# A change to a kernel

A Trainium2 kernel in raw Bass. Each change is traced through the code before it is run; then its result is given, and at the end why.

## The inputs

From the reference program:

~~~python
kernel_name = 'mk_decoder_postln_d2_seqx_r8_508bc6'
~~~

The reference program's inputs, by name, type and shape:

~~~text
x: float32 [8, 128, 256]
ctx_2048: float32 [8, 128, 256]
itok_BxS_0_1023: int32 [8, 128]
mask_BxSxS2_ff0: float32 [8, 128, 128]
L0_attn_Wq: float32 [256, 256]
L0_attn_Wk: float32 [256, 64]
L0_attn_Wv: float32 [256, 64]
L0_attn_Wo: float32 [256, 256]
L0_attn_bo: float32 [256]
L0_xattn_W_kvc: float32 [256, 64]
L0_xattn_W_dq: float32 [256, 96]
L0_xattn_W_uq: float32 [96, 2048]
L0_xattn_W_qr: float32 [96, 1024]
L0_xattn_W_uk: float32 [64, 2048]
L0_xattn_W_kr: float32 [64, 64]
L0_xattn_W_uv: float32 [64, 2048]
L0_xattn_W_o: float32 [2048, 256]
L0_ffn_w_gate: float32 [16, 256]
L0_ffn_wg: float32 [16, 256, 176]
L0_ffn_wu: float32 [16, 256, 176]
L0_ffn_wd: float32 [16, 176, 256]
L0_ffn_sg: float32 [256, 352]
L0_ffn_su: float32 [256, 352]
L0_ffn_sd: float32 [352, 256]
L1_attn_W_qkv: float32 [8192, 256]
L1_attn_W_z: float32 [4096, 256]
L1_attn_W_b: float32 [32, 256]
L1_attn_W_a: float32 [32, 256]
L1_attn_W_out: float32 [256, 4096]
L1_attn_conv_w: float32 [8192, 4]
L1_attn_dt_bias: float32 [32]
L1_attn_A_log: float32 [32]
L1_attn_norm_w: float32 [128]
L1_xattn_wq: float32 [256, 256]
L1_xattn_bq: float32 [256]
L1_xattn_wk: float32 [256, 256]
L1_xattn_bk: float32 [256]
L1_xattn_wv: float32 [256, 256]
L1_xattn_bv: float32 [256]
L1_xattn_wo: float32 [256, 256]
L1_xattn_bo: float32 [256]
L1_ffn_W_gate: float32 [16, 256]
L1_ffn_W_qkv: float32 [768, 256]
~~~

## The kernel

This version passes the check below. Parts that the changes do not touch are left out, as marked.

~~~python
from contextlib import ExitStack
import numpy as np
import concourse.bass as bass
from concourse import mybir
F32 = mybir.dt.float32
BF16 = mybir.dt.bfloat16
I32 = mybir.dt.int32
ALU = mybir.AluOpType
ACT = mybir.ActivationFunctionType
AX = mybir.AxisListType
B, S, D = 8, 128, 256
P = 128
DC = D // P
# ... lines 14 to 18 left out
def at(i, per, n):
    return i * per + n
# ... lines 21 to 34 left out
    def sb(self, name, shape, dt=F32):
        return self.ctx.enter_context(self.nc.sbuf_tensor(f"{self.tag}_{name}", shape, dt))
    def bank(self, name, dt=F32):
# ... lines 38 to 41 left out
def four(ap):
    return ap.rearrange("p (h n) -> p h n", h=4)
# ... lines 44 to 61 left out
    link(pool.affine_select(out=tile, in_=tile, compare_op=ALU.not_equal, fill=1.0, base=0,
                            pattern=[[-1, P]], channel_multiplier=1))
class Attention:
    def __init__(self, ph, name, width, banks, pbuf, ptbuf, stats, out, ident):
        self.width, self.out, self.ident = width, out, ident
        self.S, self.PT, self.O = banks
# ... lines 68 to 77 left out
    def on_tensor(self, pe, i, scores, values):
        w = self.width + 1
        for s in range(QUADS + 2):
            if s < QUADS:
                if s >= 1:
                    pe.wait_ge(self.shifted, at(i, QUADS, s))
                scores(s, self.S).then_inc(self.scores_ready, 1)
# ... lines 85 to 102 left out
    def on_scalar(self, act, i):
        for s in range(QUADS + 1):
            if s >= 1:
# ... lines 106 to 109 left out
                act.activation(self.pt[:, n % 2], four(self.PT[:, :]), ACT.Copy).then_inc(self.pt_copied, 1)
            if s < QUADS:
                act.wait_ge(self.shifted, at(i, QUADS, s + 1))
                act.activation(self.p[:, s % 2], self.p[:, s % 2], ACT.Exp).then_inc(self.exp_ready, 1)
            yield
    def on_vector(self, dve, i):
        w = self.width + 1
        for s in range(QUADS + 2):
            if s < QUADS:
# ... lines 119 to 124 left out
                dve.tensor_tensor(self.p[:, s % 2], four(self.S[:, :]), along(self.stats[:, 4 * s:4 * s + 4], P),
                                  ALU.subtract).then_inc(self.shifted, 1)
# ... lines 127 to 135 left out
class LayerNorm:
# ... lines 137 to 146 left out
    def on_vector(self, dve, i, out, x, y):
        link = Linked(dve, self.step, self.DVE_STEPS, i)
# ... lines 149 to 163 left out
        dve.tensor_scalar(out, self.r[:, :], col(5), self.rstd[:, 2:3], ALU.subtract, ALU.mult).then_inc(self.done, 1)
# ... lines 165 to 168 left out
LAT, QLAT, ROPE, XHD = 64, 96, 64, 128
LOOKBACK = 8
PAIRS = H // 2
class Layer0Lane:
    def __init__(self, nc, ctx, sems, n, ident):
        self.n = n
        ph = Phase(nc, f"a{n}", ctx, sems)
        sb = ph.sb
# ... lines 177 to 202 left out
        self.M, self.S, self.T, self.O = (ph.bank(k) for k in "MSTO")
        self.ln1, self.ln2 = LayerNorm(ph, "ln1"), LayerNorm(ph, "ln2")
        banks = (self.S, self.T, self.O)
# ... lines 206 to 208 left out
        self.x_loaded, self.ctx_loaded, self.x2_stored, self.x2_free = (
            ph.sem(k) for k in "x_loaded ctx_loaded x2_stored x2_free".split())
# ... lines 211 to 222 left out
def layer0_attention(nc, sems, d, x_src, x_dst):
    ctx = ExitStack()
    with ctx:
        ph = Phase(nc, "a", ctx, sems)
        sb, sem = ph.sb, ph.sem
# ... lines 228 to 241 left out
        factors_loaded, weights = sem("factors_loaded"), sem("weights")
        pool_step, consts = sem("pool_step"), sem("consts")
# ... lines 244 to 248 left out
        def _(sp):
            for k in factors:
                sp.dma_start(w[k][:], d[k]).then_inc(factors_loaded, 16)
            for k in shapes:
                if k not in factors:
                    sp.dma_start(w[k][:], d[k]).then_inc(weights, 16)
            for L in lanes:
                sp.dma_start(L.xt[:, :], batch(x_src, L.n)).then_inc(L.x_loaded, 16)
                sp.dma_start(L.ct[:, :], batch(d["ctx"], L.n)).then_inc(L.ctx_loaded, 16)
                sp.sem_inc(L.x2_free, 1)
            for i in range(0, B // LANES - 1):
# ... lines 260 to 262 left out
                for L in lanes:
                    sp.wait_ge(L.ln1.step, at(i, L.ln1.DVE_STEPS, 1))
                    sp.dma_start(L.xt[:, :], batch(x_src, (i + 1) * LANES + L.n)).then_inc(L.x_loaded, 16)
# ... lines 266 to 270 left out
        def _(pool):
# ... lines 272 to 288 left out
            pool.sem_inc(consts, 1)
            pool.wait_ge(weights, 16 * (len(shapes) - len(factors)))
# ... lines 291 to 301 left out
        def _(pe):
            pe.wait_ge(factors_loaded, 16 * len(factors))
            for h in range(H):
                bank, at0 = (lanes[0].M, lanes[1].M)[h // 8], (h % 8) * LAT
# ... lines 306 to 311 left out
            pe.wait_ge(weights, 16 * (len(shapes) - len(factors)))
            pe.wait_ge(consts, 1)
            pe.wait_ge(products_copied, 6)
            def start_batch(i, L):
                pe.wait_ge(L.x_loaded, at(i, 16, 16))
# ... lines 317 to 344 left out
            def lane_program(i, L, more):
# ... lines 346 to 400 left out
                for half, bank in enumerate((L.M, L.S)):
                    for n in range(4):
                        pair = 4 * half + n
# ... lines 404 to 407 left out
                for pair in range(PAIRS):
                    if pair % 4 == 0:
                        pe.wait_ge(L.latT_ready, at(i, 2, pair // 4 + 1))
# ... lines 411 to 420 left out
        def _(act):
            act.wait_ge(products_ready, 1)
            for k, bank in enumerate((lanes[0].M, lanes[1].M)):
                act.activation(wabs[:, 4 * k:4 * k + 4, :], four(bank[0:QLAT, :]), ACT.Copy).then_inc(products_copied, 1)
# ... lines 425 to 427 left out
            def start_batch(i, L):
                act.wait_ge(L.xcT_ps, i + 1)
                act.activation(L.xcT[:, :, :], four(L.M[:, :]), ACT.Copy).then_inc(L.xcT_ready, 1)
# ... lines 431 to 439 left out
            def lane_program(i, L, more):
# ... lines 441 to 461 left out
                for half, bank in enumerate((L.M, L.S)):
                    act.wait_ge(L.latT_ps, at(i, 2, half + 1))
                    act.activation(L.latT[:, 4 * half:4 * half + 4, :], four(bank[:, :]), ACT.Copy).then_inc(L.latT_ready, 1)
# ... lines 465 to 478 left out
        def _(dve):
            dve.wait_ge(weights, 16 * (len(shapes) - len(factors)))
            dve.wait_ge(consts, 1)
# ... lines 482 to 532 left out
def layout_layer0_attention(inp):
# ... lines 534 to 540 left out
    wqk = np.stack([plain, swap]).reshape(2, DC, P, 4, P).transpose(2, 0, 1, 3, 4)
# ... lines 542 to 569 left out
EXPERTS, TOP, INNER = 16, 4, 176
# ... lines 571 to 573 left out
HALF = B // 2
TOKENS = HALF * S
PARTS = 3
def layer0_experts(nc, sems, d, x_src, x_dst):
    ctx = ExitStack()
    with ctx:
        ph = Phase(nc, "b", ctx, sems)
        sb, sem = ph.sb, ph.sem
# ... lines 582 to 586 left out
        before = sb("before", [P, EXPERTS, EXPERTS])
# ... lines 588 to 596 left out
        parts = sb("parts", [P, HALF, P // EXPERTS, EXPERTS], BF16)
        partsT = sb("partsT", [P, TOKENS], BF16)
        zeros = sb("zeros", [P, TOKENS], BF16)
# ... lines 600 to 607 left out
        G, U, R, Y = (G0, G1), (U0, U1), (R0, R1), (Y0, Y1)
# ... lines 609 to 617 left out
        def _(sp):
            sp.dma_start(xt[:, :, :], x_src.rearrange("b p c -> p b c")).then_inc(s["x_loaded"], 16)
            sp.dma_start(wgate[:], d["wgate"]).then_inc(s["weights"], 16)
            for n, loaded in enumerate(group_loaded):
# ... lines 622 to 624 left out
                if n == 0:
                    sp.wait_ge(s["pool_step"], 6)
# ... lines 627 to 629 left out
            for i in range(0, 2):
                sp.wait_ge(s["xo_ready"], at(i, HALF, HALF))
                sp.dma_start(x_dst[bass.ds(i * HALF, HALF)].rearrange("b p c -> p b c"), xo[:, :, :]).then_inc(s["stored"], 16)
# ... lines 633 to 635 left out
        def _(pool):
# ... lines 637 to 649 left out
            pool.sem_inc(s["consts"], 1)
        @block.tensor
        def _(pe):
            pe.wait_ge(s["pool_step"], 2)
            pe.wait_ge(s["x_loaded"], 16)
            for h in range(2):
                for m in range(DC):
# ... lines 657 to 659 left out
                    last.then_inc(s["xT_ps"], 1)
            pe.wait_ge(s["weights"], 16)
# ... lines 662 to 667 left out
            pe.wait_ge(s["consts"], 1)
# ... lines 669 to 710 left out
        def _(act):
            for h in range(2):
                for m in range(DC):
                    act.wait_ge(s["xT_ps"], DC * h + m + 1)
# ... lines 715 to 718 left out
            for i in range(0, 2):
                act.wait_ge(s["route_step"], at(i, ROUTE, 2))
                act.activation(prob[:, 0], prob[:, 0], ACT.Exp).then_inc(s["exp_ready"], 1)
# ... lines 722 to 733 left out
                act.wait_ge(s["ln_step"], at(i, LN, LN - 1))
                act.activation(c[:, 6, :], c[:, 6, :], ACT.Sqrt).then_inc(s["rms_ready"], 1)
        @block.vector
        def _(dve):
            dve.wait_ge(s["consts"], 1)
            dve.wait_ge(s["logits_ready"], 1)
            dve.sem_inc(s["y_free"], 2)
            for i in range(0, 2):
# ... lines 742 to 761 left out
                dve.tensor_copy(parts[:, :, 2, :], route[:, 0]).then_inc(s["route_step"], 1)
# ... lines 763 to 776 left out
                for k in range(2):
                    dve.tensor_tensor(res[:, 2 * k:2 * k + 2, :], xt[:, bass.ds(i * HALF + 2 * k, 2), :],
                                      Y[k][:, :].rearrange("p (b n) -> p b n", b=2), ALU.add).then_inc(s["y_free"], 1)
# ... lines 780 to 802 left out
    return dict(wgate=inp["L0_ffn_w_gate"].T.reshape(DC, P, EXPERTS).transpose(1, 0, 2), wup=wup,
                wdown=down.reshape(ECH, P, D).transpose(1, 0, 2))
KEY_HEADS, VAL_HEADS, DK, TAPS = 16, 32, 128, 4
HB = 4
KB = HB // 2
ROUNDS = VAL_HEADS // HB
AHEAD = 3
ITEMS = HB * B
QK = 2 * KB
CHUNKS = QK + HB
# ... lines 813 to 816 left out
def layer1_delta_rule(nc, sems, d, x_src, x_dst):
    ctx = ExitStack()
    with ctx:
        ph = Phase(nc, "c", ctx, sems)
        sb, sem = ph.sb, ph.sem
        ident = sb("ident", [P, P])
        identb = sb("identb", [P, P], BF16)
        tri = sb("tri", [P, P])
# ... lines 825 to 827 left out
        wba = sb("wba", [P, DC, 2 * VAL_HEADS])
        bias = sb("bias", [P, 2, VAL_HEADS])
        normw = sb("normw", [P, 1])
        wqk = sb("wqk", [P, QK, DC * P])
        wv = sb("wv", [P, HB, DC * P])
        wcqk = sb("wcqk", [P, QK, TAPS])
        wcv = sb("wcv", [P, HB, TAPS])
        wz = sb("wz", [P, DC, HB * P])
        wout = sb("wout", [P, HB, D])
        acc = sb("acc", [P, B, D])
# ... lines 838 to 845 stand in the diff
        sq = sb("sq", [P, 2, B, S])
        root = sb("root", [P, KB, 2, B])
        nrm = sb("nrm", [P, 3, KB, 2, B])
        qinv = sb("qinv", [P, 2, KB, B])
        cj = sb("cj", [P, HB, B])
        V = sb("V", [P, HB, B, S])
        NP = sb("NP", [P, HB, B, 2, S])
        A = sb("A", [P, BL, BL])
        sm = A[:, :, :].rearrange("p a b -> p (a b)").rearrange("p (k b h) -> p k b h", k=4, b=B)
        T = sb("T", [P, BL, BL])
        T0 = sb("T0", [P, BL, BL], BF16)
# ... lines 857 to 862 stand in the diff
        yT = sb("yT", [P, 2, HB, S])
# ... lines 864 to 871 stand in the diff
            var_ready f_step y_scaled yT_ps yT_ready out_ps acc_step
            ln_step ln_log ln_rstd xo_ready stored""".split()
        s = {n: sem(n) for n in names}
        quads = [(h, q) for h in range(HB) for q in range(2)]
        units = [(h, 2 * u) for h in range(HB) for u in range(B // 2)]
        UNITS = len(units)
        flat = lambda ap: ap.rearrange("p a b -> p (a b)")
# ... lines 879 to 884 stand in the diff
            a, b = ((6, 7), (4, 5), (6, 4), (5, 6), (4, 5), (6, 7), (0, 1), (2, 3))[m]
            return banks[a], banks[b]
        def rr(t, h, q):
            return t[:, h, 4 * q:4 * q + 4]
        @block.sync
        def _(sp):
            for dst, k in ((wba, "wba"), (bias, "bias"), (normw, "normw")):
                sp.dma_start(dst[:], d[k]).then_inc(s["weights"], 16)
            sp.dma_start(acc[:, :, :], x_src.rearrange("b p c -> p b c")).then_inc(s["x_loaded"], 16)
            def load(dst, name, r, loaded):
                sp.dma_start(dst[:], d[name][bass.ds(r, 1)].rearrange("a p m n -> (a p) m n")).then_inc(s[loaded], 16)
            def load_qk(r):
                load(wqk, "wqk", r, "qk_loaded")
                load(wcqk, "wcqk", r, "qk_loaded")
            def load_v(r):
                load(wv, "wv", r, "v_loaded")
                load(wcv, "wcv", r, "v_loaded")
            def gather(i):
                for k in range(KB):
                    sp.wait_ge(s["NP_ready"], at(i, ITEMS, (k + 1) * HALF_ITEMS))
                    for r in range(NBL):
                        rows = slice(BL * r, BL * r + BL)
                        sp.dma_start(blocks[0, r, k * HALF_ITEMS:(k + 1) * HALF_ITEMS].rearrange("t j i -> j t i"),
                                     NP[rows, 2 * k:2 * k + 2, :, 0, rows].rearrange("p h b i -> p (h b) i")).then_inc(s["blocks_out"], 16)
                sp.wait_ge(s["blocks_out"], at(i, BLOCKS_OUT, BLOCKS_OUT))
                sp.dma_start(A[:, :, :], blocks[0].rearrange("r t j i -> (r t) j i")).then_inc(s["gathered"], 16)
# ... lines 911 to 916 stand in the diff
                sp.wait_ge(s["T_out"], at(i, 16, 16))
# ... lines 918 to 929 stand in the diff
            load_qk(1)
# ... lines 931 to 936 stand in the diff
                load(wz, "wz", i + 1, "z_loaded")
                sp.wait_ge(s["cv_ready"], at(i + 1, CHUNKS, QK))
                load_qk(i + 2)
                gather(i + 1)
                sp.wait_ge(s["out_ps"], at(i, B, B))
                load(wout, "wout", i + 1, "out_loaded")
            scatter(ROUNDS - 1)
            for b in range(B):
                sp.wait_ge(s["xo_ready"], b + 1)
                sp.dma_start(x_dst[bass.ds(b, 1)].rearrange("a p c -> p a c"), acc[:, bass.ds(b, 1), :]).then_inc(s["stored"], 16)
            sp.wait_ge(s["stored"], 16 * B)
        @block.gpsimd
        def _(pool):
            link = Linked(pool, s["pool_step"])
            fill_identity(pool, link, ident[:, :])
            link(pool.tensor_copy(identb[:, :], ident[:, :]))
            link(pool.memset(tri[:, :], 1.0))
            link(pool.affine_select(out=tri[:, :], in_=tri[:, :], compare_op=ALU.is_ge, fill=0.0, base=0,
# ... lines 955 to 959 left out
            link(pool.memset(T0[:, :, :], 0.0))
            link(pool.affine_select(out=T0[:, :, :], in_=T0[:, :, :], compare_op=ALU.not_equal, fill=1.0, base=0,
                                    pattern=[[1, BL], [-1, BL]], channel_multiplier=0))
# ... lines 963 to 968 stand in the diff
                    pool.wait_ge(s["C_ready"], at(i, 8, n + 1))
                    pool.tensor_tensor(rr(V, h, q), rr(Y, h, q), rr(Y, h, q), ALU.mult).then_inc(s["csq_ready"], 1)
            for i in range(0, ROUNDS):
                round_(i)
        @block.tensor
        def _(pe):
            pe.wait_ge(s["consts"], 1)
            pe.wait_ge(s["x_loaded"], 16)
            for b in range(B):
                bank = banks[b // 2]
# ... lines 979 to 981 left out
                last.then_inc(s["xT_ps"], 1)
            pe.wait_ge(s["weights"], 48)
            pe.wait_ge(s["xT_copied"], 4)
            for b in range(B):
                for c in range(DC):
# ... lines 987 to 993 stand in the diff
                    pe.wait_ge(s["qk_loaded"], at(r, 32, 32))
                if m == QK:
                    pe.wait_ge(s["v_loaded"], at(r, 32, 32))
                    pe.wait_ge(s["E_ready"], at(r, ITEMS, ITEMS))
                if m == QK + 1:
                    pe.wait_ge(s["NP_ready"], at(r, ITEMS, ITEMS))
                if m < 2 and not first:
                    used, per = (("z_ready", B), ("V_ready", 2 * HB))[m]
                    pe.wait_ge(s[used], at(r, per, 0))
                if 2 <= m < QK:
                    pe.wait_ge(s["pad_ready"], at(r, 2 * CHUNKS, 2 * m))
                for q in range(2):
                    for c in range(DC):
                        last = pe.matmul(four(pair[q][:, :]), w[:, c * P:(c + 1) * P], xT[:, c, 4 * q:4 * q + 4, :],
                                         start=c == 0, stop=c == DC - 1)
                last.then_inc(s["proj_ready"], 1)
            def norms(r, m):
                if m == 0:
                    pe.wait_ge(s["pad_ready"], at(r, 2 * CHUNKS, 2))
                pe.wait_ge(s["sq_ready"], at(r, QK, m + 1))
                for b in range(B):
                    last = pe.matmul(banks[7][:, m * B + b:m * B + b + 1], sq[:, m % 2, b, :], ones[:, :], start=True, stop=True)
                last.then_inc(s["norms_ps"], 1)
            def gcrow(i, n):
                h, q = order[n]
# ... lines 1019 to 1030 stand in the diff
                bank = banks[6 + u % 2]
                if u == 0:
                    pe.wait_ge(s["root_ready"], at(i, 1, 1))
                if u >= 2:
# ... lines 1035 to 1039 left out
            def values(i, n):
                pe.wait_ge(s["silu_ready"], at(i, CHUNKS, QK + n + 1))
                if n == 0:
                    pe.wait_ge(s["pad_ready"], at(i, 2 * CHUNKS, 2 * (QK + 1)))
                for q in range(2):
                    if n >= 1:
                        pe.wait_ge(s["V_ready"], at(i, 2 * HB, 2 * n - 1 + q))
# ... lines 1047 to 1049 left out
            def out_gate(i, b):
                if b == 0:
                    pe.wait_ge(s["z_loaded"], at(i, 16, 16))
                    pe.wait_ge(s["pad_ready"], at(i, 2 * CHUNKS, 2 * (QK + 2)))
# ... lines 1054 to 1066 left out
            def items(ps, n, lhsT, rhs):
                h, q = quads[n]
                for b in range(4):
                    last = pe.matmul(banks[n % 4][:, b * P:(b + 1) * P], lhsT(h, 4 * q + b), rhs(h, 4 * q + b), start=True, stop=True)
                last.then_inc(s[ps], 1)
            def apply(i, rep):
                y = V if rep == 0 else Y
                for n in range(8):
                    if rep == 0:
                        pe.wait_ge(s["MT_ready"], at(i, UNITS, min(UNITS - 3 + n, UNITS)))
                    else:
                        pe.wait_ge(s["y_ready"], at(i, 24, 8 * (rep - 1) + n + 1))
                    if n >= 4 or rep:
# ... lines 1080 to 1087 stand in the diff
                for m in range(QK, CHUNKS):
                    project(i, m)
                for b in range(B):
                    out_gate(i, b)
# ... lines 1092 to 1097 left out
                pe.wait_ge(s["pad_ready"], at(i, 2 * CHUNKS, 2 * CHUNKS))
# ... lines 1099 to 1104 left out
                pe.wait_ge(s["V_ready"], at(i, 2 * HB, 2 * HB))
# ... lines 1106 to 1129 left out
                for b in range(B + 1):
                    if b < B:
                        if b >= 2:
                            pe.wait_ge(s["yT_ready"], at(i, B, b - 1))
                        pe.wait_ge(s["y_scaled"], at(i, ITEMS, HB * (b + 1)))
                        for h in range(HB):
                            last = pe.transpose(banks[b % 2][:, h * P:(h + 1) * P], Y[:, h, b, :], ident[:, :])
                        last.then_inc(s["yT_ps"], 1)
                    if b >= 1:
# ... lines 1139 to 1141 left out
                            pe.wait_ge(s["acc_step"], at(i, B, m - 1))
                        for h in range(HB):
                            last = pe.matmul(banks[2 + m % 2][:, 0:D], yT[:, m % 2, h, :], wout[:, h, :], start=h == 0, stop=h == HB - 1)
                        last.then_inc(s["out_ps"], 1)
# ... lines 1146 to 1152 stand in the diff
                norms(0, m)
            for n in range(8):
                decays_and_grams(0, n)
            for i in range(0, ROUNDS - 1):
                round_(i, True)
            round_(ROUNDS - 1, False)
        @block.scalar
        def _(act):
            for n in range(4):
                act.wait_ge(s["xT_ps"], 2 * n + 2)
                act.activation(xT[:, :, 2 * n:2 * n + 2, :], banks[n][:, :].rearrange("p (b c n) -> p c b n", b=2, c=DC), ACT.Copy)\
                    .then_inc(s["xT_copied"], 1)
            ba = banks[4][:, :].rearrange("p (b k h) -> p b k h", b=B, k=2)
            act.wait_ge(s["ba_ps"], 1)
            act.activation(sm[:, 0], ba[:, :, 0, :], ACT.Exp, scale=-1.0).then_inc(s["gate_act"], 1)
            act.wait_ge(s["gate_step"], 2)
            act.activation(sm[:, 2], sm[:, 2], ACT.Exp, scale=-1.0).then_inc(s["gate_act"], 1)
            act.wait_ge(s["gate_step"], 3)
            act.activation(sm[:, 2], sm[:, 3], ACT.Ln).then_inc(s["gate_act"], 1)
            act.wait_ge(s["weights"], 48)
            act.activation(bias[:, 1, :], bias[:, 1, :], ACT.Exp).then_inc(s["gate_act"], 1)
            def copy_in(r, m, first=False):
                act.wait_ge(s["proj_ready"], at(r, CHUNKS, m + 1))
                if m >= 2 or not first:
                    act.wait_ge(s["cv_ready"], at(r, CHUNKS, m - 1))
                    act.wait_ge(s["tap0_ready"], at(r, CHUNKS, m - 1))
                pair = project_banks(m)
# ... lines 1180 to 1183 left out
            def tap0(r, m, first=False):
                act.wait_ge(s["pad_ready"], at(r, 2 * CHUNKS, 2 * m + 2))
                if m < 2 and not first:
                    act.wait_ge(s["vt_ps"], at(r, 2 * HB, 2 * m - 2))
                elif 2 <= m < QK + 2:
                    act.wait_ge(s["silu_ready"], at(r, CHUNKS, m - 1))
                elif m >= QK + 2:
                    act.wait_ge(s["vt_ps"], at(r, 2 * HB, 2 * (m - QK - 1)))
                w = wcqk[:, m, 0:1] if m < QK else wcv[:, m - QK, 0:1]
                act.activation(cv[:, m % 2], pad[:, m % 2, :, 0:S], ACT.Copy, scale=w).then_inc(s["tap0_ready"], 1)
            def silu(r, m, first=False):
                act.wait_ge(s["cv_ready"], at(r, CHUNKS, m + 1))
                dst = qkT[:, m // 2, m % 2] if m < QK else cv[:, m % 2]
                act.activation(dst, cv[:, m % 2], ACT.Silu).then_inc(s["silu_ready"], 1)
                if m < QK:
                    act.wait_ge(s["silu_ready"], at(r, CHUNKS, m + 1))
# ... lines 1200 to 1202 left out
            def take_root(r):
                act.wait_ge(s["norms_ps"], at(r, QK, QK))
                act.activation(root[:, :, :, :].rearrange("p k q b -> p (k q b)"), banks[7][:, 0:QK * B], ACT.Sqrt)\
                    .then_inc(s["root_ready"], 1)
            def out_gate(i, b):
                act.wait_ge(s["z_ps"], at(i, B, b + 1))
                act.activation(zs[:, b, :], banks[6 + b % 2][:, :], ACT.Silu).then_inc(s["z_ready"], 1)
            def copy_quad(i, ps, n, dst, ready):
                act.wait_ge(s[ps], at(i, 8, n + 1))
                act.activation(dst, four(banks[n % 4][:, :]), ACT.Copy).then_inc(s[ready], 1)
# ... lines 1213 to 1221 stand in the diff
                for b in range(B):
                    out_gate(i, b)
                silu(i, QK)
                copy_in(i, QK + 2)
                silu(i, QK + 1)
                copy_in(i, QK + 3)
                for u, (h, b0) in enumerate(units):
# ... lines 1229 to 1241 left out
                for n, (h, q) in enumerate(quads):
# ... lines 1243 to 1245 left out
                    if n % 2:
                        act.wait_ge(s["C_ready"], at(i, 8, n + 1))
                        act.activation(rr(V, h, q), rr(Y, h, q), ACT.Square).then_inc(s["csqa_ready"], 1)
# ... lines 1249 to 1255 left out
                for b in range(B):
# ... lines 1257 to 1259 left out
                    act.activation(yT[:, b % 2], four(banks[b % 2][:, :]), ACT.Copy, scale=normw[:, 0:1]).then_inc(s["yT_ready"], 1)
# ... lines 1261 to 1273 left out
            act.wait_ge(s["ln_step"], 3 * B + 1)
            act.activation(f[:, 1, 0, :], f[:, 0, 0, :], ACT.Ln).then_inc(s["ln_log"], 1)
            act.wait_ge(s["ln_log"], 1)
            act.activation(f[:, 1, 0, :], f[:, 1, 0, :], ACT.Exp, scale=-0.5).then_inc(s["ln_rstd"], 1)
        @block.vector
        def _(dve):
            link = Linked(dve, s["gate_step"])
            ba = banks[4][:, :].rearrange("p (b k h) -> p b k h", b=B, k=2)
            dve.wait_ge(s["weights"], 48)
            dve.wait_ge(s["gate_act"], 1)
            link(dve.tensor_tensor(sm[:, 1], ba[:, :, 1, :], spread(bias[:, 0, :], B), ALU.add))
            link(dve.scalar_tensor_tensor(sm[:, 2], sm[:, 1], -1.0, sm[:, 1], ALU.mult, ALU.max))
            dve.wait_ge(s["gate_act"], 2)
            link(dve.tensor_scalar(sm[:, 3], sm[:, 2], 1.0, None, ALU.add))
            dve.wait_ge(s["gate_act"], 4)
            link(dve.scalar_tensor_tensor(sm[:, 1], sm[:, 1], 0.0, sm[:, 2], ALU.max, ALU.add))
            link(dve.tensor_scalar(sm[:, 0], sm[:, 0], 1.0, None, ALU.add))
# ... lines 1291 to 1297 stand in the diff
                    dve.wait_ge(s["tap0_ready"], at(r, CHUNKS, m + 1))
                else:
                    dve.wait_ge(s["conv_step"], at(r, 2 * CHUNKS, 2 * m + t - 1))
                w = wcqk[:, m, t:t + 1] if m < QK else wcv[:, m - QK, t:t + 1]
                dve.scalar_tensor_tensor(cv[:, m % 2], pad[:, m % 2, :, t:t + S], w, cv[:, m % 2], ALU.mult, ALU.add)\
                    .then_inc(s["conv_step" if t < TAPS - 1 else "cv_ready"], 1)
            def conv(r, m):
                for t in range(1, TAPS):
                    tap(r, m, t)
            def values(i, n, q):
                dve.wait_ge(s["vt_ps"], at(i, 2 * HB, 2 * n + q + 1))
# ... lines 1309 to 1324 stand in the diff
            def decayed(r, n):
                k, q, u = n // 4, n // 2 % 2, n % 2
                dve.wait_ge(s["E_ready"], at(r, ITEMS, 8 * (n // 2) + 8))
                dve.wait_ge(s["GP_ps"], at(r, 8, n + 1))
                for b in range(2):
                    gp = banks[6 + u][:, b * 2 * P:(b + 1) * 2 * P].rearrange("p (a n) -> p a n", a=2)
                    for e in range(2):
                        h, bb = 2 * k + e, 4 * q + 2 * u + b
                        dve.scalar_tensor_tensor(NP[:, h, bb, :, :], spread(NP[:, h, bb, 1, :], 2), cj[:, h, bb:bb + 1], gp,
                                                 ALU.mult, ALU.mult).then_inc(s["NP_ready"], 1)
            def round_(i, more):
# ... lines 1336 to 1352 left out
                for rep in range(3):
                    for n, (h, q) in enumerate(quads):
                        dve.wait_ge(s["apply_ps"], at(i, 24, 8 * rep + n + 1))
                        dve.tensor_tensor(rr(Y, h, q), rr(V, h, q), four(banks[n % 4][:, :]), ALU.subtract).then_inc(s["y_ready"], 1)
# ... lines 1357 to 1379 left out
                def add_out(b):
                    dve.wait_ge(s["out_ps"], at(i, B, b + 1))
                    dve.tensor_tensor(acc[:, b, :], acc[:, b, :], banks[2 + b % 2][:, 0:D], ALU.add).then_inc(s["acc_step"], 1)
# ... lines 1383 to 1401 left out
            for i in range(0, ROUNDS - 1):
                round_(i, True)
            round_(ROUNDS - 1, False)
            dve.wait_ge(s["acc_step"], ROUNDS * B)
            link = Linked(dve, s["ln_step"])
# ... lines 1407 to 1415 stand in the diff
            for b in range(B):
                dve.tensor_scalar(acc[:, b, :], acc[:, b, :], f[:, 2, 0, b:b + 1], f[:, 1, 0, b:b + 1], ALU.subtract, ALU.mult)\
                    .then_inc(s["xo_ready"], 1)
def layout_layer1_delta_rule(inp):
    W = inp["L1_attn_W_qkv"]
    q, k, v = (a.reshape(-1, P, D) for a in np.split(W, [KEY_HEADS * DK, 2 * KEY_HEADS * DK]))
    cw = inp["L1_attn_conv_w"]
    cq, ck, cvv = (a.reshape(-1, P, TAPS) for a in np.split(cw, [KEY_HEADS * DK, 2 * KEY_HEADS * DK]))
    def rounds(k, q, v):
        kq = np.stack([k, q], axis=1).reshape(ROUNDS, QK, *k.shape[1:])
        return np.concatenate([kq, v.reshape(ROUNDS, HB, *v.shape[1:])], axis=1)
    wqkv = rounds(k, q, v).reshape(ROUNDS, CHUNKS, P, DC, P).transpose(0, 4, 1, 3, 2)
    wconv = rounds(ck, cq, cvv).transpose(0, 2, 1, 3)
    wz = inp["L1_attn_W_z"].reshape(ROUNDS, HB * P, DC, P).transpose(0, 3, 2, 1)
    wout = inp["L1_attn_W_out"].T.reshape(ROUNDS, HB, P, D).transpose(0, 2, 1, 3)
# ... lines 1431 to 1437 stand in the diff
    STEPS = 5
    def __init__(self, ph, name, per):
        self.col = ph.sb(name + "_col", [P, 2])
# ... lines 1441 to 1444 left out
    def on_vector(self, dve, i, n, src, out, step_out):
        link = Linked(dve, self.step, self.STEPS * self.per, i)
        link.n = self.STEPS * n
        link(dve.tensor_reduce(self.col[:, 0:1], src, AX.X, ALU.max, apply_absolute_value=True))
# ... lines 1449 to 1452 left out
        dve.tensor_scalar(out, self.t[:, 1, :], MAGIC, None, ALU.subtract).then_inc(self.done, 1)
        dve.wait_ge(self.done, at(i, self.per, n + 1))
class Layer1Lane:
    def __init__(self, nc, ctx, sems, n, ident):
        self.n = n
        ph = Phase(nc, f"d{n}", ctx, sems)
        sb = ph.sb
# ... lines 1460 to 1488 left out
        self.M, self.S, self.T, self.O = (ph.bank(k) for k in "MSTO")
# ... lines 1490 to 1492 left out
        banks = (self.S, self.T, self.O)
        self.cross_att = Attention(ph, "cross", HD, banks, self.pbuf, self.ptbuf, self.stats, self.osb, ident)
        self.self_att = Attention(ph, "self", HD, banks, self.pbuf, self.ptbuf, self.stats, self.osb2, ident)
        self.x_loaded, self.ctx_loaded, self.mask_loaded, self.stored = (
            ph.sem(k) for k in "x_loaded ctx_loaded mask_loaded stored".split())
# ... lines 1498 to 1511 left out
def layer1_attention(nc, sems, d, x_src, x_dst):
    ctx = ExitStack()
    with ctx:
        ph = Phase(nc, "d", ctx, sems)
        sb, sem = ph.sb, ph.sem
# ... lines 1517 to 1530 left out
        s = {n: sem(n) for n in "weights pool_step consts w8T_ps w8T_ready wstep_ps wstep_ready".split()}
# ... lines 1532 to 1536 left out
        def _(sp):
            for k in shapes:
                sp.dma_start(w[k][:], d[k]).then_inc(s["weights"], 16)
            for L in lanes:
                sp.dma_start(L.ct[:, :], batch(d["ctx"], L.n)).then_inc(L.ctx_loaded, 16)
                sp.dma_start(L.xt[:, :], batch(x_src, L.n)).then_inc(L.x_loaded, 16)
                sp.dma_start(L.mask[:, :], batch(d["mask"], L.n)).then_inc(L.mask_loaded, 16)
                sp.sem_inc(L.xo_free, 1)
            for i in range(0, B // LANES - 1):
# ... lines 1546 to 1551 left out
                for L in lanes:
                    sp.wait_ge(L.ln1.step, at(i, L.ln1.DVE_STEPS, 1))
                    sp.dma_start(L.xt[:, :], batch(x_src, (i + 1) * LANES + L.n)).then_inc(L.x_loaded, 16)
# ... lines 1555 to 1559 left out
        def _(pool):
# ... lines 1561 to 1577 left out
            pool.sem_inc(s["consts"], 1)
            pool.wait_ge(s["weights"], 16 * len(shapes))
# ... lines 1580 to 1595 left out
        def _(pe):
            pe.wait_ge(s["weights"], 16 * len(shapes))
            pe.wait_ge(s["consts"], 1)
# ... lines 1599 to 1694 left out
        def _(act):
# ... lines 1696 to 1699 left out
            act.activation(wstep_row[:, :, :], lanes[0].S[:, :].rearrange("p (k n) -> p k n", k=2), ACT.Copy).then_inc(s["wstep_ready"], 1)
# ... lines 1701 to 1715 left out
            def lane_program(i, L, more):
# ... lines 1717 to 1726 left out
                act.activation(L.prob[:, 0, :], L.prob[:, 0, :], ACT.Exp).then_inc(L.exp_ready, 1)
# ... lines 1728 to 1749 left out
        def _(dve):
            dve.wait_ge(s["weights"], 16 * len(shapes))
            dve.wait_ge(s["consts"], 1)
# ... lines 1753 to 1763 left out
            def quantize_input(i, L):
                dve.wait_ge(L.x_loaded, at(i, 16, 16))
                L.xquant.on_vector(dve, i, 0, L.xt[:, :], L.x8[:, 0, :], L.xstep[:, 0:1])
            def start_batch(i, L):
                dve.wait_ge(L.kv_ps, i + 1)
                for c in range(DC):
                    dve.tensor_scalar(L.kT[:, c, :], L.S[:, c * P:(c + 1) * P], w["bk"][:, c:c + 1], None, ALU.add).then_inc(L.kT_ready, 1)
# ... lines 1771 to 1826 left out
def layout_layer1_attention(inp):
    by_chunk = lambda a: a.reshape(DC, P, -1).transpose(1, 0, 2)
    bqo = np.broadcast_to(np.stack([inp["L1_xattn_bq"], inp["L1_xattn_bo"]])[None], (P, 2, D))
    return dict(ctx=inp["ctx_2048"], mask=inp["mask_BxSxS2_ff0"], wq8=by_chunk(inp["L1_xattn_wq"]), wo8=by_chunk(inp["L1_xattn_wo"]),
                wk=by_chunk(inp["L1_xattn_wk"].T), wv=by_chunk(inp["L1_xattn_wv"].T), bk=inp["L1_xattn_bk"].reshape(DC, P).T,
                bv=np.broadcast_to(inp["L1_xattn_bv"].reshape(1, D), (P, D)), bqo=bqo, wtop=by_chunk(inp["L1_ffn_W_gate"].T),
                wqkv=by_chunk(inp["L1_ffn_W_qkv"].T))
PHASES = (("a", layout_layer0_attention, layer0_attention), ("b", layout_layer0_experts, layer0_experts),
          ("c", layout_layer1_delta_rule, layer1_delta_rule), ("d", layout_layer1_attention, layer1_attention))
def decoder(nc, x, weights, out):
    src = x
    for n, (tag, _, build) in enumerate(PHASES):
        last = n == len(PHASES) - 1
        dst = out if last else nc.dram_tensor(f"x_after_{tag}", (B, S, D), F32, kind="Internal").ap()
        sems = []
        build(nc, sems, weights[tag], src, dst)
# ... lines 1843 to 1846 left out
        src = dst
def kernel(**inputs):
# ... lines 1849 to 1854 left out
    weights = {}
    for tag, layout, _ in PHASES:
        weights[tag] = {}
        for name, a in layout(inputs).items():
            full = f"{tag}_in_{name}"
            arrays[full] = np.ascontiguousarray(a)
            weights[tag][name] = nc.dram_tensor(full, a.shape, mybir.dt.from_np(a.dtype), kind="ExternalInput").ap()
# ... lines 1862 to 1864 left out
~~~

## The check

Each version is built for the chip and then run in the instruction-level simulator with its race detector on. The run must end, and the outputs must be finite and agree with the reference within bounds. A version can fail by a data race, a semaphore race, a deadlock, NaN or inf, wrong values, a read of memory that it has not written, or a refusal by the build. The simulator fills memory that was never written with NaN and refuses most reads of bytes that still belong to an earlier tile.

## Change 1, to the kernel above

~~~diff
--- before.py
+++ after.py
@@ -838,8 +838,11 @@
         xT = sb("xT", [P, DC, B, P])
         beta = sb("beta", [P, B, VAL_HEADS])
         g = sb("g", [P, B, VAL_HEADS])
-        gcn = sb("gcn", [P, B, VAL_HEADS])
-        gR, gcnR, betaR = (sb(n, [P, HB, B]) for n in ("gR", "gcnR", "betaR"))
+        betaR = sb("betaR", [P, HB, B])
+        pair = sb("pair", [P, 2])
+        gparts = sb("gparts", [P, 2, 2, 3, S], BF16)
+        row_side = sb("row_side", [P, 2, 4 * S], BF16)
+        col_side = sb("col_side", [P, 2, 8, S], BF16)
         pad = sb("pad", [P, 2, B, TAPS - 1 + S])
         cv = sb("cv", [P, 2, B, S])
         qkT = sb("qkT", [P, KB, 2, B, S])
@@ -857,6 +860,8 @@
         tmp = sb("tmp", [P, 256])
         Tb = sb("Tb", [P, ITEMS, P])
         Y = sb("Y", [P, HB, B, S])
+        row_base = Y[:, 0].rearrange("p b n -> p (b n)")[:, 0:4 * S]
+        col_base = Y[:, 1]
         zs = sb("zs", [P, B, HB * P])
         s2 = sb("s2", [P, HB, B])
         f = sb("f", [P, 3, HB, B])
@@ -864,8 +869,9 @@
         banks = [ph.bank(f"bank{n}") for n in range(8)]
         HALF_ITEMS = ITEMS // KB
         blocks = nc.dram_tensor("diagonal_blocks", (2, NBL, ITEMS, BL, BL), F32, kind="Internal").ap()
+        parts = nc.dram_tensor("decay_parts", (2, 2, VAL_HEADS, 4, 3, S), BF16, kind="Internal").ap()
         no_blocks = nc.dram_tensor("no_blocks", (BL, ITEMS, BL), F32, kind="Internal").ap()
-        names = """none_stored blocks_out T_out weights consts pool_step x_loaded xT_ps xT_copied ba_ps gate_step gate_act gc_ps gates_ready
+        names = """none_stored bases_loaded bases_ready parts_stored rows_loaded blocks_out T_out weights consts pool_step x_loaded xT_ps xT_copied ba_ps gate_step gate_act gc_ps gates_ready
             qk_loaded v_loaded z_loaded out_loaded gates_used proj_ready pad_ready tap0_ready conv_step cv_ready silu_ready sq_ready norms_ps
             root_ready rms_ready csqa_ready norm_step gcrow_ps E_ready GP_ps NP_ready gathered elim_step Tb_placed diag_cleared
             vt_ps V_ready z_ps z_ready MT_ps MT_ready apply_ps y_ready C_ps C_ready csq_ready s2_ready
@@ -879,6 +885,7 @@
         ELIM = 2 * (BL - 1) + 1
         BLOCKS_OUT = 16 * KB * NBL
         F_STEPS = 2 * KB + 2
+        SIDE = 16
         order = [(2 * k + e, q) for k in range(KB) for q in range(2) for e in range(2)]
         block = ctx.enter_context(nc.Block())
         def project_banks(m):
@@ -911,6 +918,15 @@
                 for r in range(NBL):
                     rows = slice(BL * r, BL * r + BL)
                     sp.dma_start(NP[rows, :, :, 0, rows].rearrange("p h b i -> p (h b) i"), no_blocks).then_inc(s["diag_cleared"], 16)
+            def load_rows(r):
+                if r >= 2:
+                    sp.wait_ge(s["gcrow_ps"], at(r - 2, 8, 8))
+                for n, (h, q) in enumerate(order):
+                    at0, head = SIDE * n, r * HB + h
+                    sp.dma_start(row_side[at0:at0 + 3, r % 2, :].rearrange("p (b t) -> p b t", b=4),
+                                 parts[0, q, head].rearrange("b p t -> p b t")).then_inc(s["rows_loaded"], 16)
+                    sp.dma_start(col_side[at0 + 3:at0 + 15, r % 2, n, :], parts[1, q, head].rearrange("b p t -> (b p) t"))\
+                        .then_inc(s["rows_loaded"], 16)
             def scatter(i):
                 sp.wait_ge(s["elim_step"], at(i, ELIM, ELIM))
                 sp.dma_start(blocks[1].rearrange("r t i j -> (r t) i j"), T[:, :, :]).then_inc(s["T_out"], 16)
@@ -918,12 +934,23 @@
                 for r in range(NBL):
                     rows = slice(BL * r, BL * r + BL)
                     sp.dma_start(Tb[rows, :, rows], blocks[1, r].rearrange("t i j -> i t j")).then_inc(s["Tb_placed"], 16)
+            sp.dma_start(row_base, d["row_side"]).then_inc(s["bases_loaded"], 16)
+            sp.dma_start(col_base, d["col_side"]).then_inc(s["bases_loaded"], 16)
             load_qk(0)
             load_v(0)
             load(wz, "wz", 0, "z_loaded")
             load(wout, "wout", 0, "out_loaded")
             sp.wait_ge(s["consts"], 1)
             sp.dma_start(no_blocks, Tb[0:BL, :, 0:BL]).then_inc(s["none_stored"], 16)
+            for k in range(2):
+                sp.wait_ge(s["gate_step"], 12 + k)
+                for b in range(4):
+                    sp.dma_start(parts[k, :, :, b].rearrange("q h p t -> h q p t"), gparts[VAL_HEADS * b:VAL_HEADS * b + VAL_HEADS, k])\
+                        .then_inc(s["parts_stored"], 16)
+            sp.wait_ge(s["bases_ready"], 4)
+            sp.wait_ge(s["parts_stored"], 128)
+            load_rows(0)
+            load_rows(1)
             sp.wait_ge(s["none_stored"], 16)
             sp.wait_ge(s["proj_ready"], QK)
             sp.wait_ge(s["cv_ready"], QK)
@@ -931,6 +958,8 @@
             gather(0)
             for i in range(ROUNDS - 1):
                 scatter(i)
+                if 2 <= i + 1 < ROUNDS:
+                    load_rows(i + 1)
                 sp.wait_ge(s["cv_ready"], at(i, CHUNKS, CHUNKS))
                 load_v(i + 1)
                 sp.wait_ge(s["z_ps"], at(i, B, B))
@@ -963,6 +992,10 @@
             link(pool.memset(Tb[:, :, :], 0.0))
             link(pool.memset(pad[:, :, :, :], 0.0))
             pool.memset(ones[:, :], 1.0).then_inc(s["consts"], 1)
+            pool.wait_ge(s["bases_loaded"], 32)
+            for k in range(2):
+                pool.tensor_copy(row_side[:, k, :], row_base).then_inc(s["bases_ready"], 1)
+                pool.tensor_copy(col_side[:, k, :, :], col_base).then_inc(s["bases_ready"], 1)
             def round_(i):
                 for n in range(0, 8, 2):
                     h, q = quads[n]
@@ -987,7 +1020,9 @@
                     last = pe.matmul(banks[4][:, 64 * b:64 * b + 64], xT[:, c, b, :], wba[:, c, :], start=c == 0, stop=c == DC - 1)
             last.then_inc(s["ba_ps"], 1)
             pe.wait_ge(s["gate_step"], 6)
-            pe.matmul(banks[5][:, 0:B * VAL_HEADS], tri[:, :], flat(g[:, :, :]), start=True, stop=True).then_inc(s["gc_ps"], 1)
+            for q in range(2):
+                last = pe.matmul(banks[3][:, q * S:(q + 1) * S], flat(g[:, 4 * q:4 * q + 4, :]), tri[:, :], start=True, stop=True)
+            last.then_inc(s["gc_ps"], 1)
             def project(r, m, first=False):
                 pair, w = project_banks(m), wqk[:, m] if m < QK else wv[:, m - QK]
                 if m == 0:
@@ -1019,12 +1054,11 @@
                 bank = banks[4 + n % 2]
                 if n == 0:
                     pe.wait_ge(s["pad_ready"], at(i, 2 * CHUNKS, 2 * QK))
+                    pe.wait_ge(s["rows_loaded"], at(i, 256, 256))
                 if n >= 2:
                     pe.wait_ge(s["E_ready"], at(i, ITEMS, 4 * (n - 1)))
                 pe.matmul(four(bank[:, :]), identb[:, :], spread(hiddenb[:, :], 4), start=True, stop=False)
-                for b in range(4):
-                    last = pe.matmul(bank[:, b * P:(b + 1) * P], gR[:, h, 4 * q + b:4 * q + b + 1].broadcast_to([P, P]), tri[:, :],
-                                     start=False, stop=b == 3)
+                last = pe.matmul(bank[:, :], col_side[:, i % 2, n, :], row_side[:, i % 2, :], start=False, stop=True)
                 last.then_inc(s["gcrow_ps"], 1)
             def gram(i, u):
                 k, b0 = u // 4, 2 * (u % 4)
@@ -1080,8 +1114,6 @@
                         pe.wait_ge(s["y_ready"], at(i, 24, 8 * rep + n - 3))
                     items("apply_ps", n, lambda h, b: NP[:, h, b, 0, :], lambda h, b: y[:, h, b, :])
             def decays_and_grams(r, n):
-                if n == 0:
-                    pe.wait_ge(s["gates_used"], at(r, 3, 3))
                 gcrow(r, n)
                 gram(r, n)
             def round_(i, more):
@@ -1146,7 +1178,7 @@
                     if more and b + AHEAD + 2 < 8:
                         decays_and_grams(i + 1, b + AHEAD + 2)
                 pe.wait_ge(s["acc_step"], at(i, B, B))
-            pe.wait_ge(s["gate_step"], 8)
+            pe.wait_ge(s["gate_step"], 7)
             for m in range(QK):
                 project(0, m, first=True)
             for m in range(QK):
@@ -1213,9 +1245,7 @@
             def decays(r, n):
                 h, q = order[n]
                 act.wait_ge(s["gcrow_ps"], at(r, 8, n + 1))
-                for b in range(4):
-                    act.activation(NP[:, h, 4 * q + b, 1, :], banks[4 + n % 2][:, b * P:(b + 1) * P], ACT.Exp,
-                                   bias=gcnR[:, h, 4 * q + b:4 * q + b + 1]).then_inc(s["E_ready"], 1)
+                act.activation(NP[:, h, 4 * q:4 * q + 4, 1, :], four(banks[4 + n % 2][:, :]), ACT.Exp).then_inc(s["E_ready"], 4)
             def round_(i, more):
                 copy_in(i, QK)
                 copy_in(i, QK + 1)
@@ -1291,7 +1321,14 @@
             link(dve.scalar_tensor_tensor(g[:, :, :], sm[:, 1], -1.0, spread(bias[:, 1, :], B), ALU.mult, ALU.mult))
             link(dve.reciprocal(beta[:, :, :], sm[:, 0]))
             dve.wait_ge(s["gc_ps"], 1)
-            link(dve.tensor_scalar(flat(gcn[:, :, :]), banks[5][:, 0:B * VAL_HEADS], -1.0, None, ALU.mult))
+            gc = banks[3][:, 0:2 * S].rearrange("p (q t) -> p q t", q=2)
+            rest = tmp[:, 0:2 * S].rearrange("p (q t) -> p q t", q=2)
+            link(dve.tensor_copy(gparts[:, 0, :, 0, :], gc))
+            link(dve.tensor_tensor(rest, gc, gparts[:, 0, :, 0, :], ALU.subtract))
+            link(dve.tensor_copy(gparts[:, 0, :, 1, :], rest))
+            link(dve.tensor_tensor(rest, rest, gparts[:, 0, :, 1, :], ALU.subtract))
+            link(dve.tensor_copy(gparts[:, 0, :, 2, :], rest))
+            link(dve.tensor_scalar(gparts[:, 1], gparts[:, 0], -1.0, None, ALU.mult))
             dve.wait_ge(s["consts"], 1)
             def tap(r, m, t):
                 if t == 1:
@@ -1309,16 +1346,14 @@
                 dve.tensor_tensor(rr(V, n, q), four(banks[4 + q][:, :]), along(nrm[:, 0, n // 2, 0, 4 * q:4 * q + 4], P), ALU.mult)\
                     .then_inc(s["V_ready"], 1)
             def gates(r):
-                for dst, src in ((gR, g), (gcnR, gcn), (betaR, beta)):
-                    dve.tensor_copy(dst[:, :, :], src[:, :, bass.ds(r * HB, HB)].rearrange("p b h -> p h b"))\
-                        .then_inc(s["gates_used"], 1)
+                dve.tensor_copy(betaR[:, :, :], beta[:, :, bass.ds(r * HB, HB)].rearrange("p b h -> p h b")).then_inc(s["gates_used"], 1)
             def factors(r):
                 link = Linked(dve, s["norm_step"], 3 + KB, r)
                 dve.wait_ge(s["root_ready"], at(r, 1, 1))
                 link(dve.tensor_scalar(nrm[:, 0], root[:, :, :, :], TINY, None, ALU.max))
                 link(dve.reciprocal(nrm[:, 1], nrm[:, 0]))
                 link(dve.tensor_tensor(nrm[:, 2], nrm[:, 1], nrm[:, 1], ALU.mult))
-                dve.wait_ge(s["gates_used"], at(r, 3, 3))
+                dve.wait_ge(s["gates_used"], r + 1)
                 for k in range(KB):
                     link(dve.tensor_tensor(cj[:, 2 * k:2 * k + 2, :], betaR[:, 2 * k:2 * k + 2, :], spread(nrm[:, 2, k, 0, :], 2), ALU.mult))
                 link.close()
@@ -1407,9 +1442,9 @@
             for b in range(B):
                 dve.bn_stats(cj[:, 0, 0:6], acc[:, b, :]).then_inc(s["ln_step"], 1)
                 dve.wait_ge(s["ln_step"], 3 * b + 1)
-                dve.bn_aggr(gR[:, 0, 0:2], cj[:, 0, 0:6]).then_inc(s["ln_step"], 1)
+                dve.bn_aggr(pair[:, :], cj[:, 0, 0:6]).then_inc(s["ln_step"], 1)
                 dve.wait_ge(s["ln_step"], 3 * b + 2)
-                dve.tensor_copy(f[:, 2, 0:2, b], gR[:, 0, 0:2]).then_inc(s["ln_step"], 1)
+                dve.tensor_copy(f[:, 2, 0:2, b], pair[:, :]).then_inc(s["ln_step"], 1)
                 dve.wait_ge(s["ln_step"], 3 * b + 3)
             dve.tensor_scalar(f[:, 0, 0, :], f[:, 2, 1, :], LN_EPS, None, ALU.add).then_inc(s["ln_step"], 1)
             dve.wait_ge(s["ln_rstd"], 1)
@@ -1431,7 +1466,12 @@
     wba = np.concatenate([inp["L1_attn_W_b"], inp["L1_attn_W_a"]]).T.reshape(DC, P, 2 * VAL_HEADS).transpose(1, 0, 2)
     bias = np.broadcast_to(np.stack([inp["L1_attn_dt_bias"], inp["L1_attn_A_log"]])[None], (P, 2, VAL_HEADS))
     wqk, wcqk = (np.concatenate([a, a[:1]]) for a in (wqkv.reshape(ROUNDS, P, CHUNKS, DC * P)[:, :, :QK], wconv[:, :, :QK]))
-    return dict(wqk=wqk, wcqk=wcqk, wv=wqkv.reshape(ROUNDS, P, CHUNKS, DC * P)[:, :, QK:], wcv=wconv[:, :, QK:], wz=wz, wout=wout, wba=wba, bias=bias, normw=inp["L1_attn_norm_w"].reshape(P, 1))
+    row_side, col_side = np.zeros((8, 16, 4, S), np.float32), np.zeros((8, 16, 8, S), np.float32)
+    for n in range(8):
+        col_side[n, 0:3, n] = 1.0
+        for b in range(4):
+            row_side[n, 3 + 3 * b:6 + 3 * b, b] = 1.0
+    return dict(row_side=row_side.reshape(P, 4 * S), col_side=col_side.reshape(P, 8, S), wqk=wqk, wcqk=wcqk, wv=wqkv.reshape(ROUNDS, P, CHUNKS, DC * P)[:, :, QK:], wcv=wconv[:, :, QK:], wz=wz, wout=wout, wba=wba, bias=bias, normw=inp["L1_attn_norm_w"].reshape(P, 1))
 LEVELS, QUANT_EPS = 127.0, 1e-8
 MAGIC = 1.5 * 2.0 ** 23
 class Quantizer:
~~~

### Trace

1. Hunks in order.
- Buffers: `gcn`, `gR`, `gcnR` go; `pair`, `gparts` [P,2,2,3,S], `row_side` [P,2,512] and `col_side` [P,2,8,S] (bf16) arrive.
- `row_base` and `col_base` are views of `Y`.
- DRAM `parts` (2,2,32,4,3,S); semaphores `bases_loaded`, `bases_ready`, `parts_stored`, `rows_loaded`; `SIDE = 16`.
- Sync: `load_rows`, base loads, eight `parts` stores, `load_rows(0)`, `load_rows(1)`, later `load_rows(i + 1)`.
- Pool: four base copies.
- Tensor: cumulative sums into `banks[3]`; `gcrow` becomes one wide matmul; the `gates_used` wait goes; the start wait drops from `gate_step` 8 to 7.
- Scalar: one Exp per quad, incrementing `E_ready` by 4.
- Vector: a three-way bf16 split, shorter `gates`, `pair` in the final norm.
- Layout: two fp32 base arrays.

2. Space. Per partition, growth is 8+3072+2048+4096 bytes, less 1024+128+128, so 7944 bytes. The printed buffers of this phase (NP 32768; V, qkT, Tb, Y, zs 16384 each; seven or so of about 8 KiB; smaller weights) come to roughly 185 KiB before growth. The Trainium skill's SBUF page gives about 208 KiB usable. No overflow appears, though a few declarations are left out.

3. `gate_step` counts. Links 1 to 5 end with the `sm[:, 0]` add, 6 is `g`, 7 is `beta`. The new ones are 8 (part 0), 9 (rest), 10 (part 1), 11 (rest), 12 (part 2), 13 (negated parts). Sync's `wait_ge(s["gate_step"], 12 + k)` thus releases k=0 after part 2 and k=1 after the negation. The counts match.

4. Is bank 3 safe? PE passed `xT_copied` 4 before the earlier `ba` matmuls, so the x transposes in it have been copied. `project_banks` touches bank 3 only at m=7, the pair (2,3). That is after QK convolutions, which the vector queue performs after these links. The early start at `gate_step` 7 touches banks 4 to 7; the `ba` view of bank 4 was read at step 1. Closed.

5. Does the new sum equal the old one? lhsT is `flat(g[:, 4 * q:4 * q + 4, :])`, 128 columns indexed b*32+h; rhs is `tri`. Output partition b*32+h, column t holds sum_j g[j]·tri[j,t], the old sum transposed. The vector reads have one PSUM tensor each. `tmp` is 256 fp32 wide, exactly `2 * S`. Three bf16 pieces hold about 24 mantissa bits.

6. The stores. For b=3, `gparts[96:128, k]` is [32,2,3,S]; the destination `parts[k, :, :, 3]` is q,h,p,t rearranged to h,q,p,t. Shapes agree. Eight stores give 8·16 = 128, matching `sp.wait_ge(s["parts_stored"], 128)`, so all of `parts` has landed before any row load.

7. Bases. Two DMAs give 32, which Pool awaits in full; its four copies give 4, which Sync awaits in full. Could `Y` be overwritten first? `Y`'s printed round-0 writer needs `apply_ps`, which needs matrices built from the gather that Sync issues after `bases_ready`. Closed by `sp.wait_ge(s["bases_ready"], 4)`. Pool issues the `consts` increment before waiting on `bases_loaded`, so no cycle with Sync's `consts` wait.

8. The wide matmul's arithmetic. For n=0, partitions 0..2 of `row_side` carry gc[b,t] and `col_side` 1. Partitions 3..14 carry the -gc parts in `col_side` and a block indicator in `row_side`. The product is gc[b,t] - gc[b,j]. For n'=7 (partitions 112..126), `col_side[..., 0, :]` stays zero from the base, so it adds nothing. Partition 15 is zero in both. This replaces the old matmul plus the bias `gcnR`. Operands are bf16 SBUF, the output one 512-column bank, start on the mask matmul, stop on this one. Correct, provided the rows have landed.

9. `E_ready` adds 4 per quad: after n quads 4n, 32 per round. Waits `4 * (n - 1)` and `8 * (n // 2) + 8` fall on multiples of 4. The Trainium skill lists compute increments as by 1. Whether an increment of 4 on a compute instruction is refused cannot be read from the printed lines; `dve.sem_inc(s["y_free"], 2)` is a different instruction. It stays a small doubt.

10. `gates_used` now rises once a round, and `r + 1` matches. The PE wait served `gR`, which is gone. `pair` is written by `bn_aggr` before its read. Other `gates` ordering lines are left out.

11. `rows_loaded`. One `load_rows` issues 8·2 = 16 DMAs, 256 increments. PE waits `at(i, 256, 256)`: 256 for round 0, 512 for round 1. Is each value reachable only by its own round's DMAs? Sync issues
`load_rows(0)`
`load_rows(1)`
with nothing between: the guard `if r >= 2:` skips the wait for both. So 32 DMAs on one semaphore are in flight, 512 increments, while PE's round-0 wait asks for 256.

12. Can round 1 supply part of those 256? The Trainium skill's DMA page says completion is not FIFO per issuing engine, and that two in-flight DMAs sharing a semaphore can pass the earlier one's threshold with the later one's engine completions. Here the 3-partition and 12-partition copies use few engines, and the sequencer posts the remaining 16 - k at once, which makes early counts from round 1 plainly possible. For example, a 3-partition DMA of round 1 may post 13 immediately, standing in for 13 increments of a round-0 copy. PE could then read `row_side[:, 0, :]` before it is filled.

13. Does another wait cover it? Before round 0's `gcrow`, PE waits on `pad_ready` and `rows_loaded` only in the printed lines. Sync's next waits (`none_stored`, `proj_ready`, `cv_ready`) do not involve `rows_loaded`. Nothing printed orders round 0's row DMAs ahead of round 1's increments. The suspicion stands.

14. Later rounds. `load_rows(2)` follows `scatter(1)`, whose `elim_step` needs round 1's decays, hence PE passed 512. Rounds 2 to 7 therefore have at most one load outstanding against the wait. Slot reuse is guarded by `gcrow_ps` at r-2. Only the opening pair is at fault.

15. Contrast within the same program: `load_qk(1)` comes after `cv_ready` reaches QK, so `qk_loaded` 32 was already consumed; `weights` 48 and `v_loaded` 32 wait for everything issued.

16. Weighing. Values, counts, banks and space close. The fault is PE's wait for 256 that increments of two unordered load groups can meet, present in the program on every schedule. It is a semaphore race first, with a possible stale read of `row_side` behind it. The residual doubts are the increment of 4 and how strictly same-queue DMA increments are judged. The forecast is a semaphore race on `rows_loaded`.

Verdict before the run: it fails with a semaphore race (chance of passing: 17 in 100).

### Result

The version failed with a semaphore race.

~~~text
SemaphoreRace: PE (I-5818) waits for semaphore $104 c_rows_loaded >= 256, which can be met by SP (I-5206) (incremented it to 16), SP (I-5207) (incremented it to 32), SP (I-5208) (incremented it to 48), SP (I-5209) (incremented it to 64), SP (I-5210) (incremented it to 80), SP (I-5211) (incremented it to 96), SP (I-5212) (incremented it to 112), SP (I-5213) (incremented it to 128), SP (I-5214) (incremented it to 144), SP (I-5215) (incremented it to 160), SP (I-5216) (incremented it to 176), SP (I-5217) (incremented it to 192), SP (I-5218) (incremented it to 208), SP (I-5219) (incremented it to 224), SP (I-5220) (incremented it to 240), SP (I-5221) (incremented it to 256) and also by SP (I-5222) (incremented it to 272), SP (I-5223) (incremented it to 288), SP (I-5224) (incremented it to 304), SP (I-5225) (incremented it to 320), SP (I-5226) (incremented it to 336), SP (I-5227) (incremented
~~~

## Trying a fix

Step 11 found it, with steps 12 and 13: PE's `c_rows_loaded >= 256` can be met by I-5206 to I-5221 of `load_rows(0)` and by I-5222 onward of `load_rows(1)`, where the message is cut. Round 1 must be issued after the first 256 landed; only the opening pair lacks that.

~~~diff
--- before.py
+++ after.py
@@ -951,4 +951,5 @@
             sp.wait_ge(s["parts_stored"], 128)
             load_rows(0)
+            sp.wait_ge(s["rows_loaded"], 256)
             load_rows(1)
             sp.wait_ge(s["none_stored"], 16)
~~~

Every round-1 increment now follows the 256 that PE counts. `load_rows(2)` still follows `scatter(1)`, which needs PE past 512, so later rounds stay ordered. The new wait depends only on DMAs already issued, so it adds no cycle, and no count or space changes. What remains is a fault that the race hid, perhaps in left-out lines about `NP` or `gates`; none shows in the printed ones. Chance of passing: 86 in 100.

The patched version passed the check.

The run confirms that the added `sp.wait_ge(s["rows_loaded"], 256)` leaves no race that the check finds; the patched version was not run on a chip. It cures the fault by real order. It gives up the overlap of the two opening loads and holds back Sync's later work until round 0's rows land. Starting the loop's `load_rows(i + 1)` at round 1, after `scatter(0)`, would be another place; that was not run. The sentence that round 1 must be issued after the first 256 landed is stricter than the rule: a semaphore for each slot would also separate the two counts.

## Why change 1 failed

The deciding rule is in the Trainium skill's DMA page: DMAs in flight on one semaphore can fill each other's count. An increment that a wait for at least a count does not count is safe when it is ordered after the wait, or after the increments that the wait counts. Before the change the per-round gates came from Vector's in-order copies, counted on `gates_used`, with no DMA between.

On a chip (not run) the same page makes harm real: HWDGE posts 16 − k at once and completion is not FIFO, so PE could read `row_side[:, 0, :]` or `col_side` before round 0's rows land.

The trace in hindsight. The deciding steps were 11 and 12: two unguarded `load_rows` calls, and the early 16 − k counts; a 3-partition DMA with k = 3 does post 13. Step 13 rightly found no other wait covering it, though its "only" is too narrow: before round 0's `gcrow` PE also waits in printed lines on `gate_step`, `qk_loaded` and `sq_ready`, none of which covers the rows; step 14's argument is why the opening pair alone had to be mended. One figure is off: step 2 counts seven or so printed buffers of about 8 KiB, while there are five (`xT`, `pad`, `cv`, `sq`, `acc`); its conclusion about space stands. The result settles step 9's doubt: the increment of 4 on `E_ready` was built and stays in the patched version. Step 16's doubt about how same-queue DMA increments are judged is settled too: sharing the queue alone does not order them. Step 2 rested partly on declarations left out, and step 10 left the `gates` ordering open for the same reason; the patched version keeps both unchanged.

To carry over. When a change prefetches into two slots before the first consumer's wait, check whether both loads increment one semaphore: a threshold for the first can be met by the second's DMAs, so each slot in flight needs its own, or the second load has to be ordered after the consumer's wait or after the first's full count, or the consumer has to wait for everything issued.
